# A change to a kernel

A Trainium2 kernel in raw Bass. Each change is traced through the code before it is run; then its result is given, and at the end why.

## The inputs

The reference program's inputs, by name, type and shape:

~~~text
x: float32 [8, 256, 128]
ctx_1024: float32 [8, 1601, 128]
mask_BxS2_bf0: bool [8, 1601]
g_xattn: float32 [1]
g_ffn: float32 [1]
L0_xattn_Wq: float32 [128, 1024]
L0_xattn_bq: float32 [1024]
L0_xattn_Wk: float32 [128, 1024]
L0_xattn_bk: float32 [1024]
L0_xattn_Wv: float32 [128, 1024]
L0_xattn_bv: float32 [1024]
L0_xattn_Wo: float32 [1024, 128]
L0_xattn_bo: float32 [128]
L0_ffn_W1: float32 [8, 128, 512]
L0_ffn_b1: float32 [8, 512]
L0_ffn_W2: float32 [8, 512, 128]
L0_ffn_b2: float32 [8, 128]
L0_ffn_Wr: float32 [128, 8]
L0_ffn_br: float32 [8]
~~~

## The kernel

This version passes the check below. Parts that the changes do not touch are left out, as marked.

~~~python
import concourse.bass as bass
from concourse import mybir
from contextlib import ExitStack
fp32 = mybir.dt.float32
bf16 = mybir.dt.bfloat16
i32 = mybir.dt.int32
u8 = mybir.dt.uint8
ALU = mybir.AluOpType
ACT = mybir.ActivationFunctionType
AX = mybir.AxisListType
P = 128
B, S, D = 8, 256, 128
SK = 1601
H, DK = 16, 64
E, F = 8, 512
# ... lines 16 to 18 left out
FC = F // P
# ... lines 20 to 25 left out
MASKED = -1e30 / SCALE
# ... lines 27 to 37 left out
EARLY = ((B - 1) * S - E * (P - 1) + P - 1) // P
# ... lines 39 to 42 left out
class Count:
    def __init__(self, engine, sem):
        self.engine, self.sem, self.base, self.n = engine, sem, 0, 0
    def up(self, instruction):
        instruction.then_inc(self.sem, 1)
        self.n += 1
    def wait(self):
        self.engine.wait_ge(self.sem, self.base + self.n)
    def enter(self, turn, each):
        self.fixed, self.base, self.n, self.each = self.base + self.n, self.base + self.n + turn * each, 0, each
    def leave(self, turns):
        assert self.n == self.each, (self.n, self.each)
        self.base, self.n = self.fixed + turns * self.each, 0
def settle(engine):
    engine.nop(nofuse=True)
def wait(engine, sem, value):
    if not isinstance(value, int) or value > 0:
        engine.wait_ge(sem, value)
def flamingo_layer(nc, x, ctx_in, mask, g_attn, g_ffn, wq, bq, wk, bk, wv, bv, wo, bo, w1, b1, w2, b2, wr, br, out):
    ctx = ExitStack()
    with ctx:
        def sb(name, shape, dt=fp32):
            return ctx.enter_context(nc.sbuf_tensor(name, shape, dt))
# ... lines 66 to 72 left out
        nat = sb("nat", [P, W1R * (F + FC)])
# ... lines 74 to 101 left out
        w_in = sb("w_in", [P, W2R * FC * D])
        wq_s, wk_s, wv_s = (w_in[:, i * H * DK:(i + 1) * H * DK] for i in range(3))
        wo_s = sb("wo_s", [P, PAIRS, D])
        B1_AT, W2_AT = F, F + FC
        PACK = W2_AT + FC * D
        packs = sb("packs", [P, E, PACK])
        w1_s = packs[:, :, 0:F]
        w2_s = packs[:, :, W2_AT:PACK].rearrange("p e (c d) -> p e c d", c=FC)
        wr_s = sb("wr_s", [P, E])
        NB = 3 * PAIRS + E * FC
        bias_rows = sb("bias_rows", [NB, P])
        bias_T = sb("bias_T", [P, NB])
        relu_b1 = sb("relu_b1", [P, E, FC])
        relu_col = sb("relu_col", [P, E, FC, E])
        others_p = sb("others_p", [P, E])
        ones_f = sb("ones_f", [P, E])
# ... lines 118 to 123 left out
        ident = sb("ident", [P, P])
        before = sb("before", [P, P], bf16)
# ... lines 126 to 153 left out
        rank = sb("rank", [P, QT, E])
        slot_f = sb("slot_f", [P, QT])
        slot_i = sb("slot_i", [P, QT], i32)
        iota_i = sb("iota_i", [P, 64], i32)
        e_less = sb("e_less", [P, E])
        next_row = sb("next_row", [P, E])
        region = sb("region", [P, E])
        pad_rows = sb("pad_rows", [P, PADS, ROW])
        steps_f = sb("steps_f", [1, B * QT])
        tile_f = sb("tile_f", [1, NTILES])
        early_e = sb("early_e", [1, E + 1])
        before_e = sb("before_e", [1, E])
        jump_late = sb("jump_late", [1, E])
        start_late = sb("start_late", [1, 1])
        count_1 = sb("count_1", [1, E])
        full_c = sb("full_c", [1, E, B * QT])
        tiles_e = sb("tiles_e", [1, E])
        tiles_to = sb("tiles_to", [1, E])
        jump = sb("jump", [1, E])
        passed = sb("passed", [1, NTILES, E])
        jumped = sb("jumped", [1, NTILES, E])
        tab_f = sb("tab_f", [1, 2, NTILES])
        tile_expert = sb("tile_expert", [1, NTILES], i32)
# ... lines 177 to 183 stand in the diff
        tile_out = sb("tile_out", [P, RING, D])
        tile_T = sb("tile_T", [P, 2, P])
        w1_now = nat[:, :].rearrange("p (r n) -> p r n", r=W1R)
        w2_now = w_in[:, :].rearrange("p (r n) -> p r n", r=W2R)
        hidden = sb("hidden", [P, 2, F])
        ps_s = [pb("ps_s0"), pb("ps_s1")]
        ps_t = [pb("ps_t0"), pb("ps_t1")]
        ps_o = pb("ps_o")
        ps_q = pb("ps_q")
        ps_kv = pb("ps_kv")
        ps_w = pb("ps_w")
        ps_lg = ps_w[:, 0:QT * E].rearrange("p (t e) -> p t e", e=E)
        ps_rk = ps_w[:, 0:QT * E].rearrange("p (t e) -> p t e", e=E)
        ps_ct = ps_w[:, QT * E:QT * E + E]
        ps_wvo, ps_blind = ps_w[:, 0:D], ps_w[:, S:S + QT * B]
        ps_mean, ps_y = ps_w[:, 0:P], ps_w[:, P:P + D]
        kv_banks, q_banks = [ps_t[0], ps_t[1], ps_o], [ps_q, ps_kv, ps_w]
# ... lines 201 to 207 stand in the diff
        ld_wq, ld_wk, ld_wv = ([sem(f"ld_w{n}{half}") for half in range(2)] for n in "qkv")
        ld_wo, ld_mask0, ld_x1 = sem("ld_wo"), sem("ld_mask0"), sem("ld_x_second")
        ld_bias, ld_small, ld_mask, ld_ffn = sem("ld_bias"), sem("ld_small"), sem("ld_mask"), sem("ld_ffn")
        ld_ctx = sem("ld_ctx")
        ident_ready, const_ready = sem("ident_ready"), sem("const_ready")
        tails_zero = sem("tails_zero")
        pool_chain, dve_chain = sem("pool_chain"), sem("dve_chain")
        biasT_done, biasT_ready = sem("biasT_done"), sem("biasT_ready")
        tg_ready, tgbo_ready = sem("tg_ready"), sem("tgbo_ready")
        xnorm_ready, ctxnow_ready = sem("xnorm_ready"), sem("ctxnow_ready")
        inT_done, inT_ready = sem("inT_done"), sem("inT_ready")
        first_cT_done, first_cT_ready = sem("first_cT_done"), sem("first_cT_ready")
        q_done, kv_done = sem("q_done"), sem("kv_done")
        k_kept, v_kept = sem("k_kept"), sem("v_kept")
        q_act = sem("q_act")
        k01_done, v01_done = sem("k01_done"), sem("v01_done")
        q_first, q_last = sem("q_first"), sem("q_last")
        scores_done, max_ready, exp_done = sem("scores_done"), sem("max_ready"), sem("exp_done")
        inv_ready, prob_ready = sem("inv_ready"), sem("prob_ready")
        probT_done, probT_kept = sem("probT_done"), sem("probT_kept")
        pv_done, oT_kept = sem("pv_done"), sem("oT_kept")
        wo_done, x2_ready = sem("wo_done"), sem("x2_ready")
# ... lines 230 to 240 left out
        empty_done, empty_kept, rest_done, rest_ready = (sem("empty_done"), sem("empty_kept"), sem("rest_done"),
# ... lines 242 to 247 left out
        tileT_done, tileT_kept = sem("tileT_done"), sem("tileT_kept")
        w1_early = sem("w1_early")
        w1_ready, w2_ready, h_done, h_kept = sem("w1_ready"), sem("w2_ready"), sem("h_done"), sem("h_kept")
# ... lines 251 to 254 left out
        def _(sp):
# ... lines 256 to 285 left out
            for e in range(E):
                sp.dma_start(w2_s[:, e], w2[e].rearrange("(c p) d -> p c d", p=P)).then_inc(ld_ffn, 16)
            sp.dma_start(b2_s[:, :], b2).then_inc(ld_ffn, 16)
# ... lines 289 to 294 left out
            sp.wait_ge(const_ready, CONSTS)
# ... lines 296 to 306 left out
                sp.dma_start(tile_in[:, k], sorted_rows[bass.ds(early_at[k], P), :]).then_inc(tile_loaded[k], 16)
            sp.wait_ge(table_ready, 1)
            for k in range(EARLY, RING):
                at = sp.value_load(tile_row[0:1, k:k + 1], min_val=0, max_val=PADROW)
                if k == EARLY:
                    sp.wait_ge(scattered, 16 * NT)
                sp.dma_start(tile_in[:, k], sorted_rows[bass.ds(at, P), :]).then_inc(tile_loaded[k], 16)
            with sp.Fori(1, NTILES // RING) as i:
                for r in range(RING):
                    at = sp.value_load(tile_row[0:1, bass.ds(i * RING + r, 1)], min_val=0, max_val=PADROW)
                    sp.wait_ge(out_stored[r], i * 16)
                    sp.dma_start(tile_in[:, r], sorted_rows[bass.ds(at, P), :]).then_inc(tile_loaded[r], 16)
            for r in range(RING):
                sp.wait_ge(out_stored[r], 16 * (TURNS + (r < EARLY)))
        @block.gpsimd
        def _(pool):
            g = nc.gpsimd
            n = Count(pool, pool_chain)
            n.up(g.memset(ident[:, :], 0.0))
            n.wait()
            g.affine_select(out=ident[:, :], in_=ident[:, :], compare_op=ALU.not_equal, fill=1.0, base=0,
                            pattern=[[-1, P]], channel_multiplier=1).then_inc(ident_ready, 1)
            n.up(g.memset(causal[:, :], 0.0))
            n.up(g.memset(ones_b[:, :], 1.0))
            n.up(g.memset(ones_f[:, :], 1.0))
            n.up(g.memset(eye[:, :, :], 0.0))
            n.wait()
            for c0 in (0, 2 * P):
                g.affine_select(out=causal[:, c0:c0 + P], in_=causal[:, c0:c0 + P], compare_op=ALU.is_ge,
                                fill=MASKED, base=0, pattern=[[-1, P]], channel_multiplier=1
                                ).then_inc(const_ready, 1)
            g.affine_select(out=before[:, :], in_=ones_b[:, :], compare_op=ALU.is_gt, fill=0.0, base=0,
                            pattern=[[1, P]], channel_multiplier=-1).then_inc(const_ready, 1)
            g.memset(mean_w[:, :], 1.0 / SK).then_inc(const_ready, 1)
            g.memset(ones_r[:, :], 1.0).then_inc(const_ready, 1)
            g.memset(relu_b1[:, :, :], 0.0).then_inc(const_ready, 1)
            n.up(g.iota(iota_i[:, :], pattern=[[1, 64]], base=0, channel_multiplier=0))
            g.iota(token_ids[:, :], pattern=[[P, NT]], base=0, channel_multiplier=1).then_inc(const_ready, 1)
            g.memset(early_e[:, :], 0.0).then_inc(const_ready, 1)
            n.wait()
            g.tensor_scalar(e_less[:, :], iota_i[:, 0:E], -1000.0, None, ALU.add).then_inc(const_ready, 1)
            g.tensor_scalar(region[:, :], iota_i[:, 0:E], float(CAP), None, ALU.mult).then_inc(const_ready, 1)
            g.tensor_scalar(next_row[:, :], iota_i[:, 0:E], float(CAP), None, ALU.mult).then_inc(const_ready, 1)
            g.tensor_scalar(tile_f[:, :], iota_i[0:1, 0:NTILES], 1.0, None, ALU.mult).then_inc(const_ready, 1)
            g.tensor_scalar(steps_f[:, :], iota_i[0:1, 0:B * QT], float(P), None, ALU.mult
# ... lines 352 to 364 stand in the diff
                    settle(pool)
                for t, (lo, hi) in enumerate(((0, P), (P, W3))):
                    g.tensor_scalar(prob[:, slot, lo:hi], prob[:, slot, lo:hi], row_inv[:, slot, t:t + 1], 1.0,
                                    ALU.mult, ALU.mult).then_inc(prob_ready, 1)
            def sum_context(b):
                pool.wait_ge(ld_ctx, 32 * b + 32)
                g.tensor_tensor(ctx_buf[:, 0:6, :], ctx_buf[:, 0:6, :], ctx_buf[:, 6:12, :], ALU.add
                                ).then_inc(half_summed, 1)
                pool.wait_ge(half_summed, b + 1)
                g.tensor_tensor(ctx_buf[:, 9:12, :], ctx_buf[:, 0:3, :], ctx_buf[:, 3:6, :], ALU.add
                                ).then_inc(csum_ready, 1)
            def residual_of(b):
                wait(pool, x2_ready, 2 * b)
                pool.wait_ge(ld_x[1], 16)
                pool.wait_ge(y_kept, b + 1)
                g.tensor_tensor(residual[:, :, :], x_nat[:, bass.ds(b * QT, QT), :],
                                tg_bo[:, None, :].to_broadcast([P, QT, D]), ALU.add).then_inc(base_ready, 1)
                g.tensor_tensor(blind_y[:, :, :], tg_mean[:, None, :].to_broadcast([P, QT, D]),
                                blind_col[:, bass.ds(b, 1), :].rearrange("p o t -> p (o t)")[:, :, None].to_broadcast(
                                    [P, QT, D]), ALU.mult).then_inc(blindy_ready, 1)
                pool.wait_ge(base_ready, b + 1)
                pool.wait_ge(blindy_ready, b + 1)
                g.tensor_tensor(residual[:, :, :], residual[:, :, :], blind_y[:, :, :], ALU.add
# ... lines 388 to 408 left out
                        if last:
                            pool.wait_ge(padded, 16 * (E + 1))
                        scatter(b - 1)
                    if first and j == 0:
                        sum_context(0)
            for j in range(SUMS):
                for h in range(2):
                    normalise(j, h, 2 * j + h)
            pool.wait_ge(tg_ready, 1)
            g.tensor_scalar(tg_bo[:, :], bo_all[:, :], tg[:, 0:1], None, ALU.mult).then_inc(tgbo_ready, 1)
            batch(0, first=True)
            with pool.Fori(1, B - 1) as b:
                batch(b)
            batch(B - 1, last=True)
            out_rows = out.rearrange("b s d -> (b s) d")
            def store(tile, r):
                pool.wait_ge(out_ready, tile + 1)
                settle(pool)
                g.indirect_dma_start(
                    out=out_rows, out_offset=bass.IndirectOffsetOnAxis(
                        ap=tile_in[:, r, 2 * D:ROW].bitcast(i32), axis=0),
                    in_=tile_out[:, r, :], in_offset=None, bounds_check=B * S - 1, oob_is_err=False
                ).then_inc(out_stored[r], 16)
# ... lines 432 to 440 stand in the diff
                    store(i * RING + EARLY + r, (EARLY + r) % RING)
        @block.scalar
        def _(act):
            s = nc.scalar
            def context_now(b):
                act.wait_ge(ld_c[1], 16 * (B - 1))
                wait(act, inT_done, b)
                s.activation(ctx_now[:, :, :], ctx_nat[:, bass.ds(b * QT, QT), :], ACT.Copy
                             ).then_inc(ctxnow_ready, 1)
            def keep_inT(b):
                act.wait_ge(inT_done, b + 1)
                s.activation(in_T[:, :], ps_q[:, :], ACT.Copy).then_inc(inT_ready, 1)
            def keep_q(p, j, bank=ps_q):
                act.wait_ge(q_done, p + 1)
                s.activation(q_T[:, j, :], bank[:, 0:S], ACT.Identity,
                             bias=bias_T[:, j:j + 1]).then_inc(q_act, 1)
            def keep_kv(p, j, bank=ps_kv):
                act.wait_ge(kv_done, p - 1)
                s.activation(k_T[:, j, :], bank[:, 0:S], ACT.Identity,
                             bias=bias_T[:, PAIRS + j:PAIRS + j + 1]).then_inc(k_kept, 1)
                s.activation(v_nat[:, :, j * P:(j + 1) * P],
                             bank[:, S:2 * S].rearrange("p (t n) -> p t n", t=QT), ACT.Copy).then_inc(v_kept, 1)
# ... lines 463 to 475 left out
            def keep_wvT(half):
                act.wait_ge(wvT_done, half + 1)
                s.activation(wv_T[:, half * (PAIRS // 2):(half + 1) * (PAIRS // 2), :],
# ... lines 479 to 589 left out
            def keep_tileT(tile, r):
                act.wait_ge(tileT_done, tile + 1)
                s.activation(tile_T[:, r % 2, :], ps_x[r % 2][:, 0:P], ACT.Copy).then_inc(tileT_kept, 1)
            def keep_hidden(tile, r):
                act.wait_ge(h_done, tile + 1)
                for c in range(FC):
# ... lines 596 to 614 left out
        def _(dve):
            v = nc.vector
            n = Count(dve, dve_chain)
            def inverse_root_step(step, a, y, t, final):
                n.wait()
                if step == 0:
                    n.up(v.tensor_scalar(y.bitcast(i32), a.bitcast(i32), -0.5, RS_MAGIC, ALU.mult, ALU.add))
# ... lines 622 to 625 left out
                else:
                    n.up(v.scalar_tensor_tensor(out=final if step == 9 else y, in0=t, scalar=1.5, in1=y,
                                                op0=ALU.add, op1=ALU.mult))
# ... lines 629 to 635 left out
            def norm_scales(lo, hi, step):
                if step == 0:
                    n.wait()
                    n.up(v.tensor_scalar(rs_a[:, lo:hi], mv[:, lo:hi, 1], EPS, None, ALU.add))
# ... lines 640 to 645 left out
            def normalise_x(b):
                wait(dve, inT_done, b)
                for t in range(QT):
                    i = b * QT + t
                    v.tensor_scalar(x_norm[:, t, :], x_nat[:, bass.ds(i, 1), :], rstd[:, bass.ds(i, 1)],
                                    nmr[:, bass.ds(i, 1)], ALU.mult, ALU.add).then_inc(xnorm_ready, 1)
            def mask_of(b):
                for lo, hi, keys in ((0, P, P), (P, W3, S)):
                    n.up(v.scalar_tensor_tensor(out=mask_now[:, lo:hi], in0=mask_all[:, bass.ds(b, 1), 0:keys],
                                                scalar=MASKED, in1=causal[:, lo:hi], op0=ALU.mult, op1=ALU.add))
                n.wait()
            def maximum(p, h, slot):
# ... lines 658 to 661 left out
                for t, (lo, hi) in enumerate(((0, P), (P, W3))):
                    v.tensor_tensor_reduce(out=masked[:, slot % 2, lo:hi], in0=ps_s[slot % 2][:, lo:hi],
                                           in1=mask_now[:, lo:hi], scale=-SCALE, scalar=FLOOR, op0=ALU.add,
# ... lines 665 to 678 left out
            def second_norm(b, step, bank=ps_w):
                a, y, t_ = rs_a[:, 0:QT], rs_y[:, 0:QT], rs_t[:, 0:QT]
                if step == 0:
# ... lines 682 to 684 left out
                    for t in range(QT):
                        v.scalar_tensor_tensor(out=rows[:, t, 0:D], in0=bank[:, t * D:(t + 1) * D],
                                               scalar=tg[:, 0:1], in1=residual[:, t, :], op0=ALU.mult, op1=ALU.add
# ... lines 688 to 698 left out
                elif step == 3:
                    n.wait()
                    n.up(v.tensor_scalar(a, mv2[:, :, 1], EPS, None, ALU.add))
                elif step < 14:
                    inverse_root_step(step - 4, a, y, t_, rstd2[:, :])
# ... lines 704 to 707 left out
                elif step == 15:
                    n.wait()
                    for t in range(QT):
                        v.tensor_scalar(rows[:, t, D:2 * D], rows[:, t, 0:D], rstd2[:, t:t + 1], nmr2[:, t:t + 1],
                                        ALU.mult, ALU.add).then_inc(rows_ready, 1)
            def choose(b, step):
                number = e_less[:, None, :].to_broadcast([P, QT, E])
                if step == 0:
                    dve.wait_ge(logits_done, b + 1)
                    n.up(v.tensor_tensor(logits[:, :, :], ps_lg, br_all[:, None, :].to_broadcast([P, QT, E]), ALU.add))
# ... lines 718 to 735 left out
            def place(b, step):
                if step == 0:
                    dve.wait_ge(rank_done, b + 1)
                    n.wait()
                    n.up(v.tensor_tensor(rank[:, :, :], ps_rk, next_row[:, None, :].to_broadcast([P, QT, E]), ALU.add))
                elif step == 1:
                    n.wait()
                    n.up(v.tensor_tensor(rank[:, :, :], rank[:, :, :], choice[:, :, :], ALU.mult))
                    n.up(v.tensor_tensor(next_row[:, :], next_row[:, :], ps_ct, ALU.add))
# ... lines 745 to 755 left out
            def bias_columns(step):
# ... lines 757 to 760 left out
                else:
                    n.wait()
                    v.tensor_tensor(relu_col[:, :, :, :], relu_b1[:, :, :, None].to_broadcast([P, E, FC, E]),
                                    eye[:, :, None, :].to_broadcast([P, E, FC, E]), ALU.mult).then_inc(col_ready, 1)
            def tiles_so_far(extra):
                n.up(v.scalar_tensor_tensor(out=count_1[:, :], in0=next_row[0:1, :], scalar=float(extra),
                                            in1=region[0:1, :], op0=ALU.add, op1=ALU.subtract))
# ... lines 768 to 784 left out
            def first_rows(k0, k1):
                n.up(v.scalar_tensor_tensor(out=tab_f[:, 1, k0:k1], in0=tile_f[:, 0:k1 - k0], scalar=float(P),
                                            in1=tab_f[:, 1, k0:k1], op0=ALU.mult, op1=ALU.add))
            def early_table(step):
# ... lines 789 to 791 left out
                elif step == 1:
                    n.up(v.tensor_tensor_scan(tiles_to[:, :], ones_r[0:1, 0:E], tiles_e[:, :], 0.0, ALU.mult, ALU.add))
                    n.up(v.tensor_scalar(jump[:, :], tiles_e[:, :], -float(P), float(CAP), ALU.mult, ALU.add))
# ... lines 795 to 797 left out
                elif step == 3:
                    jumps_of(0, EARLY)
                    n.up(v.tensor_scalar(before_e[:, :], before_e[:, :], float(EARLY), None, ALU.add))
# ... lines 801 to 808 left out
                elif step == 6:
                    n.up(v.tensor_scalar(tile_row[:, 0:EARLY], tab_f[:, 1, 0:EARLY], float(PADROW), None, ALU.min))
                    n.up(v.tensor_scalar(jump_late[:, :], jump_late[:, :], float(P), float(CAP), ALU.mult, ALU.add))
                elif step == 7:
                    v.engine_nop().then_inc(early_table_ready, 1)
            def late_table(step):
# ... lines 815 to 819 left out
                elif step == 2:
                    n.up(v.tensor_tensor_scan(tiles_to[:, :], ones_r[0:1, 0:E], tiles_e[:, :], 0.0, ALU.mult, ALU.add))
                    n.up(v.scalar_tensor_tensor(out=jump[:, :], in0=tiles_e[:, :], scalar=-float(P),
                                                in1=jump_late[:, :], op0=ALU.mult, op1=ALU.add))
# ... lines 824 to 831 left out
                elif step == 7:
                    n.up(v.tensor_scalar(tile_row[:, EARLY:NTILES], tab_f[:, 1, EARLY:NTILES], start_late[0:1, 0:1],
                                         float(PADROW), ALU.add, ALU.min))
# ... lines 835 to 847 left out
            def between(b, j, at, first, last):
# ... lines 849 to 861 left out
                    if here == 36:
                        sum_context(b + 1)
                    return
                if not last:
                    if here == 36:
                        sum_context(b + 1)
                    if 4 <= here < 20:
                        second_norm(b - 1, here - 4)
                    if 30 <= here < 36:
                        choose(b - 1, here - 30)
                    if 38 <= here < 42:
                        place(b - 1, here - 38)
                    return
                if here == 0:
                    n.wait()
                    v.tensor_copy(pad_at[:, :], next_row[0:1, :]).then_inc(pad_ready, 1)
                for step in LAST_NORM.get(here, ()):
                    second_norm(b - 1, step)
                for step in LAST_CHOOSE.get(here, ()):
                    choose(b - 1, step)
                for step in LAST_PLACE.get(here, ()):
                    place(b - 1, step)
                for step in LAST_TABLE.get(here, ()):
# ... lines 885 to 891 stand in the diff
                if 38 <= here < 38 + EARLY:
                    early_w2(here - 38)
            def batch(b, first=False, last=False):
                for j in range(PAIRS):
                    p = 8 * b + j
                    ahead = not (last and j >= PAIRS - AHEAD)
                    if j == 0 and not last:
                        normalise_x(b + 1)
                    if not (last and j >= PAIRS - SUMS):
                        fix_sums(p + SUMS, 2 * (j + SUMS) % SLOTS)
                        invert_sums(p + SUMS, 2 * (j + SUMS) % SLOTS)
                    for h in range(2):
                        if ahead:
                            maximum(p + AHEAD, h, (2 * (j + AHEAD) + h) % SLOTS)
                        between(b, j, h, first, last)
                    for h in range(2):
                        if not (last and j == PAIRS - 1):
                            keep_probT(p + 1, h, (2 * j + 2 + h) % SLOTS)
                        between(b, j, 2 + h, first, last)
                    between(b, j, 4, first, last)
                    between(b, j, 5, first, last)
                    if j == PAIRS - AHEAD - 1 and not last:
                        dve.wait_ge(max_ready, 4 * 8 * (b + 1))
# ... lines 915 to 929 left out
            dve.wait_ge(const_ready, 2)
            mask_of(0)
            dve.wait_ge(biasT_ready, 1)
            def first_q(j):
                dve.wait_ge(q_done, j + 1)
                v.tensor_scalar(q_T[:, j, :], q_banks[j % 3][:, 0:S], bias_T[:, j:j + 1], None, ALU.add
# ... lines 936 to 968 left out
            dve.wait_ge(const_ready, CONSTS)
# ... lines 970 to 972 left out
            dve.wait_ge(const_ready, CONSTS)
# ... lines 974 to 978 left out
            def weights_of(tile, r, part):
                if part == 0:
                    wait(dve, h_kept, FC * (tile - W1R + 1))
                    v.tensor_copy(w1_now[:, r % W1R, :], packs[:, bass.ds(expert, 1), 0:W2_AT]).then_inc(w1_ready, 1)
                else:
                    wait(dve, y2_done, tile - W2R + 1)
                    v.tensor_copy(w2_now[:, r % W2R, :], packs[:, bass.ds(expert, 1), W2_AT:PACK]
                                  ).then_inc(w2_ready, 1)
            def rest_to(tile, r, turn, expert):
                dve.wait_ge(tile_loaded[r], 16 * turn + 16)
                v.scalar_tensor_tensor(out=tile_in[:, r, 0:D], in0=rest_all[:, bass.ds(expert, 1), :],
                                       scalar=tg[:, 1:2], in1=tile_in[:, r, 0:D], op0=ALU.mult, op1=ALU.add
                                       ).then_inc(based, 1)
            def finish(tile, r):
                dve.wait_ge(y2_done, tile + 1)
                dve.wait_ge(based, tile + 1)
                v.scalar_tensor_tensor(out=tile_out[:, r, :], in0=ps_out[r % 2][:, 0:D], scalar=tg[:, 1:2],
                                       in1=tile_in[:, r, 0:D], op0=ALU.mult, op1=ALU.add).then_inc(out_ready, 1)
            def early_rest(tile):
                rest_to(tile, tile, 0, experts[tile])
            dve.wait_ge(rest_loaded, 16)
            for tile in range(2):
                early_rest(tile)
            for step in range(16):
                second_norm(B - 1, step, ps_q)
            early_rest(2)
# ... lines 1005 to 1024 stand in the diff
            weights_of(EARLY, EARLY, 1)
            early_rest(6)
            rest_to(EARLY, EARLY, 0, expert)
            with dve.Fori(0, TURNS) as i:
                for r in range(RING):
                    tile = i * RING + EARLY + r
                    expert = expert_of(tile + 1)
                    weights_of(tile + 1, EARLY + r + 1, 0)
                    finish(tile - 2, (EARLY + r - 2) % RING)
                    weights_of(tile + 1, EARLY + r + 1, 1)
                    rest_to(tile + 1, (EARLY + r + 1) % RING, i + (EARLY + r + 1) // RING, expert)
            for tile in range(MT - 2, MT):
                finish(tile, tile % RING)
        @block.tensor
        def _(pe):
            t_ = nc.tensor
            def mm(out_, lhsT, rhs, start=True, stop=True, loose=False):
                return t_.matmul(out_, lhsT, rhs, start=start, stop=stop, skip_group_check=loose)
            def input_transposes(b):
                pe.wait_ge(xnorm_ready, 2 * b + 2)
                pe.wait_ge(ctxnow_ready, b)
                all_q_kept(b - 1)
                for t in range(QT):
                    t_.transpose(ps_q[:, t * P:(t + 1) * P], x_norm[:, t, :], ident[:, :])
                for t in range(QT):
                    last = t_.transpose(ps_q[:, S + t * P:S + (t + 1) * P], ctx_now[:, t, :], ident[:, :])
# ... lines 1051 to 1059 left out
            def project_q(b, j):
# ... lines 1061 to 1065 left out
                mm(ps_q[:, 0:S], wq_s[:, j * P:(j + 1) * P], xT).then_inc(q_done, 1)
            def keys_and_values(j, bank):
                mm(bank[:, 0:S], wk_s[:, j * P:(j + 1) * P], cT)
                for t in range(QT):
                    last = mm(bank[:, S + t * P:S + (t + 1) * P], cT[:, t * P:(t + 1) * P],
                              wv_s[:, j * P:(j + 1) * P])
                last.then_inc(kv_done, 1)
            def project_kv(b, j):
# ... lines 1074 to 1076 left out
                keys_and_values(j, ps_kv)
            def first_k(j):
                mm(kv_banks[j][:, 0:S], wk_s[:, j * P:(j + 1) * P], cT).then_inc(k01_done, 1)
            def first_v(j):
                for t in range(QT):
                    last = mm(ps_o[:, j * S + t * P:j * S + (t + 1) * P], cT[:, t * P:(t + 1) * P],
# ... lines 1083 to 1096 left out
            def first_q(j):
# ... lines 1098 to 1100 left out
                mm(q_banks[j % 3][:, 0:S], wq_s[:, j * P:(j + 1) * P], xT).then_inc(q_done, 1)
            def scores(p, j, b):
# ... lines 1103 to 1110 left out
                for t in range(QT):
                    for h in range(2):
                        mine = slice(h * DK, (h + 1) * DK)
                        last = mm(ps_s[h][:, t * P:t * S + (t + 1) * P - t * P], q_T[mine, j, t * P:(t + 1) * P],
                                  k_T[mine, j, 0:(t + 1) * P])
                last.then_inc(scores_done, 1)
            def transpose_probs(p, h, slot):
# ... lines 1118 to 1120 left out
                for i in range(3):
                    last = t_.transpose(ps_t[slot % 2][:, i * P:(i + 1) * P], prob[:, slot, i * P:(i + 1) * P],
                                        ident[:, :])
                last.then_inc(probT_done, 1)
            def values(p, j):
# ... lines 1126 to 1128 left out
                for t in range(QT):
                    for h in range(2):
                        slot = (2 * j + h) % TSLOTS
                        last = mm(ps_o[h * DK:(h + 1) * DK, t * P:S],
# ... lines 1133 to 1135 left out
            def output_projection(b):
                wait(pe, slots_ready, b)
                pe.wait_ge(y_kept, b + 1)
                for c in range(PAIRS):
                    if c >= PAIRS - 2:
                        pe.wait_ge(oT_kept, 8 * b + c + 1)
                    for t in range(QT):
                        last = mm(ps_w[:, t * P:(t + 1) * P], o_T[:, c, t * P:(t + 1) * P], wo_s[:, c, :],
                                  start=c + t == 0, stop=c == PAIRS - 1, loose=True)
                last.then_inc(wo_done, 1)
            def norm_transposes(b, upto):
                pe.wait_ge(rows_ready, 2 * b + 2)
                wait(pe, y_kept, upto)
                for t in range(QT):
                    last = t_.transpose(ps_w[:, S + t * P:S + (t + 1) * P], rows[:, t, D:2 * D], ident[:, :])
                last.then_inc(x2T_done, 1)
            def router(b):
                pe.wait_ge(x2T_kept, b + 1)
                for t in range(QT):
                    last = mm(ps_lg[:, t, :], x2_T[:, t * P:(t + 1) * P], wr_s[:, :])
                last.then_inc(logits_done, 1)
            def ranks(b):
                pe.wait_ge(choice_ready, b + 1)
                mm(ps_rk[:, 0, :], before[:, :], choice_b[:, 0, :])
                mm(ps_rk[:, 1, :], before[:, :], choice_b[:, 1, :], stop=False)
                mm(ps_rk[:, 1, :], ones_b[:, :], choice_b[:, 0, :], start=False)
                mm(ps_ct, ones_b[:, :], choice_b[:, 0, :], stop=False)
                mm(ps_ct, ones_b[:, :], choice_b[:, 1, :], start=False).then_inc(rank_done, 1)
            def wv_transposes(half):
                wait(pe, wvT_kept, half)
                for i in range(PAIRS // 2):
                    c = half * (PAIRS // 2) + i
                    last = t_.transpose(ps_w[:, i * P:(i + 1) * P], wv_s[:, c * P:(c + 1) * P], ident[:, :])
                last.then_inc(wvT_done, 1)
            def wv_through_wo():
                pe.wait_ge(wvT_kept, 2)
                pe.wait_ge(ld_wo, 16)
                pe.wait_ge(blind_ready, 1)
                for c in range(PAIRS):
                    mm(ps_wvo, wv_T[:, c, :], wo_s[:, c, :], start=c == 0, stop=c == PAIRS - 1)
                for t in range(QT):
                    last = t_.transpose(ps_blind[:, t * B:(t + 1) * B], blind[:, t * P:(t + 1) * P], ident[0:B, 0:B])
                last.then_inc(wvo_done, 1)
            def mean_of(b):
                pe.wait_ge(ctx_sum_ready, b + 1)
                wait(pe, x2_ready, 2 * b)
                mm(ps_mean, ctx_sum[:, :], mean_w[:, :]).then_inc(mean_done, 1)
            def mean_through_wvo(b):
                pe.wait_ge(mean_kept, b + 1)
                mm(ps_y, ctx_mean[:, :], wvo[:, :]).then_inc(y_done, 1)
            def last_projection(c):
                b = B - 1
                if c == 0:
                    all_q_kept(b)
                pe.wait_ge(oT_kept, 8 * b + c + 1)
                for t in range(QT):
                    last = mm(ps_q[:, t * P:(t + 1) * P], o_T[:, c, t * P:(t + 1) * P], wo_s[:, c, :],
                              start=c + t == 0, stop=c == PAIRS - 1, loose=True)
# ... lines 1194 to 1211 stand in the diff
                wait(pe, tileT_kept, tile - 1)
                t_.transpose(ps_x[r % 2][:, 0:P], tile_in[:, r, D:2 * D], ident[:, :]).then_inc(tileT_done, 1)
            def batch(b, first=False, last=False):
                for j in range(PAIRS):
                    p = 8 * b + j
                    if not (last and j >= PAIRS - AHEAD):
                        scores(p + AHEAD, (j + AHEAD) % PAIRS, b + (j + AHEAD) // PAIRS)
                    for h in range(2):
                        if not (last and j == PAIRS - 1):
                            transpose_probs(p + 1, h, (2 * j + 2 + h) % SLOTS)
                    if not last and j > 0:
                        project_q(b + 1, j - 1)
                        project_kv(b + 1, j - 1)
                    if first and 2 <= j < 4:
                        wv_transposes(j - 2)
                    if first and j == 4:
                        wv_through_wo()
                    if j == (5 if first else 0 if last else 1):
                        if first:
                            pe.wait_ge(wvo_kept, 1)
                            pe.wait_ge(blind_kept, 1)
                        mean_of(b)
                    if j == (6 if first else 1 if last else 2):
                        mean_through_wvo(b)
                    if j == 6 and not first and not last:
                        ranks(b - 1)
                    if last:
                        if j == 2:
                            norm_transposes(b - 1, b + 1)
                        if j == 3:
# ... lines 1242 to 1249 stand in the diff
                    if last and j > 0:
                        last_projection(j - 1)
                    if j == 0 and not last:
                        input_transposes(b + 1)
                    if j == 3 and not first and not last:
                        norm_transposes(b - 1, b + 1)
                    if j == 4 and not first and not last:
                        router(b - 1)
                if last:
                    tile_transpose(0, 0)
                    last_projection(PAIRS - 1)
                elif first:
                    project_kv(b + 1, 7)
                    output_projection(b)
                    project_q(b + 1, 7)
                else:
# ... lines 1266 to 1276 stand in the diff
            pe.wait_ge(ld_wk[0], 16)
            first_k(0)
            pe.wait_ge(xnorm_ready, QT)
            for t in range(QT):
                last = t_.transpose(ps_s[1][:, t * P:(t + 1) * P], x_norm[:, t, :], ident[:, :])
            last.then_inc(inT_done, 1)
            first_k(1)
            pe.wait_ge(inT_ready, 1)
            first_q(0)
            pe.wait_ge(ld_wv[0], 16)
            first_v(0)
            scores(0, 0, 0)
            first_v(1)
            first_kv(2)
            first_q(1)
            first_kv(3)
            first_q(2)
            scores(1, 1, 0)
            first_kv(4)
            first_q(3)
            first_kv(5)
            first_q(4)
            scores(2, 2, 0)
# ... lines 1300 to 1303 left out
            pe.wait_ge(const_ready, CONSTS)
# ... lines 1305 to 1313 left out
            def first_product(tile, r, early=False):
# ... lines 1315 to 1319 left out
                wait(pe, h_kept, FC * (tile - 1))
                for c in range(FC):
                    last = mm(ps_h[r % 2][:, c * P:(c + 1) * P], w1_now[:, r % W1R, c * P:(c + 1) * P],
                              tile_T[:, r % 2, :])
                last.then_inc(h_done, 1)
            def second_product(tile, r):
                wait(pe, out_ready, tile - 1)
                for c in range(FC):
                    pe.wait_ge(h_kept, FC * tile + c + 1)
                    last = mm(ps_out[r % 2][:, 0:D], hidden[:, r % 2, c * P:(c + 1) * P],
                              w2_now[:, r % W2R, c * D:(c + 1) * D], start=c == 0, stop=c == FC - 1)
                last.then_inc(y2_done, 1)
            first_product(0, 0, True)
            tile_transpose(1, 1)
            for tile in range(1, EARLY):
                if tile == LN_AT:
                    norm_transposes(B - 1, B)
                first_product(tile, tile, True)
                if tile == LN_AT:
                    router(B - 1)
                if tile == LN_AT + 1:
                    ranks(B - 1)
                if tile < EARLY - 1:
                    tile_transpose(tile + 1, tile + 1)
                pe.wait_ge(w2_ready, tile)
                second_product(tile - 1, tile - 1)
            pe.wait_ge(w2_ready, EARLY)
            second_product(EARLY - 1, EARLY - 1)
            tile_transpose(EARLY, EARLY % RING)
            for tile in range(EARLY, MT):
                first_product(tile, tile % RING)
                tile_transpose(tile + 1, (tile + 1) % RING)
                if tile > EARLY:
                    pe.wait_ge(w2_ready, tile)
# ... lines 1354 to 1360 stand in the diff
LAST_PLACE = {27: (0, 1), 28: (2, 3)}
# ... lines 1362 to 1368 stand in the diff
        'L0_xattn_Wv', 'L0_xattn_bv', 'L0_xattn_Wo', 'L0_xattn_bo', 'L0_ffn_W1', 'L0_ffn_b1', 'L0_ffn_W2', 'L0_ffn_b2',
        'L0_ffn_Wr', 'L0_ffn_br']
def kernel(**inputs):
    import numpy as np
    import concourse.bacc as bacc
    from concourse.bass_utils import run_bass_kernel_spmd
    nc = bacc.Bacc("TRN2", target_bir_lowering=False, num_devices=1)
    arrays, args = {}, []
    for name in _INS:
        a = np.ascontiguousarray(inputs[name])
        arrays[f"in_{name}"] = a
        args.append(nc.dram_tensor(f"in_{name}", a.shape, mybir.dt.from_np(a.dtype), kind="ExternalInput").ap())
    result = nc.dram_tensor("out_0", (B, S, D), fp32, kind="ExternalOutput").ap()
    flamingo_layer(nc, *args, result)
    r = run_bass_kernel_spmd(nc, [arrays], core_ids=[0])
    return r.results[0]["out_0"]
~~~

## The check

Each version is built for the chip and then run in the instruction-level simulator with its race detector on. The run must end, and the outputs must be finite and agree with the reference within bounds. A version can fail by a data race, a semaphore race, a deadlock, NaN or inf, wrong values, a read of memory that it has not written, or a refusal by the build. The simulator fills memory that was never written with NaN and refuses most reads of bytes that still belong to an earlier tile. The race detector takes semaphore waits and drains, with what follows from them, as order. Queue order serves between TensorE's matmuls and transposes, except in the row-tile case below; on another engine it does not order a compute instruction's write after an earlier compute instruction's read, whatever the distance. It also counts as data races, when nothing orders them, two engines on one PSUM bank and 32-partition quadrant, reads included; two matmuls from different row tiles of one tiling mode into one bank and quadrant; and two Pool instructions in which different Q7 cores both read or both write the same 16 partitions, the cores being counted from each operand's start partition. A wait on an engine's compute instruction covers its earlier compute instructions. Most reads of SBUF or PSUM bytes last written under another tensor's name are refused, padding included.

## Change 1, to the kernel above

~~~diff
--- before.py
+++ after.py
@@ -177,7 +177,7 @@
         tile_row = sb("tile_row", [1, NTILES], i32)
         pad_at = sb("pad_at", [1, E], i32)
         b2_s = sb("b2_s", [E, D])
-        empty = sb("empty", [E, D])
+        empty = sb("empty", [P, D])
         rest = sb("rest", [E, D])
         rest_all = sb("rest_all", [P, E, D])
         tile_in = sb("tile_in", [P, RING, ROW])
@@ -201,7 +201,7 @@
         ps_x = ps_s
         ps_h = ps_t
         ps_out = [ps_o, ps_kv]
-        ps_c = ps_kv[0:E, 0:D]
+        ps_c = [ps_kv[g * QUAD:g * QUAD + E, 0:D] for g in range(P // QUAD)]
         ps_rest = ps_kv[0:E, D:2 * D]
         ld_x = [sem(f"ld_x{b}") for b in range(2)]
         ld_c = [sem(f"ld_c{b}") for b in range(2)]
@@ -352,13 +352,18 @@
                             ).then_inc(const_ready, 1)
             g.affine_select(out=eye[:, :, :], in_=eye[:, :, :], compare_op=ALU.not_equal, fill=1.0, base=0,
                             pattern=[[1, E], [-1, E]], channel_multiplier=0).then_inc(const_ready, 1)
-            g.affine_select(out=others_p[:, :], in_=ones_f[:, 0:E], compare_op=ALU.not_equal, fill=0.0, base=0,
-                            pattern=[[-1, E]], channel_multiplier=1).then_inc(const_ready, 1)
+            n.up(g.affine_select(out=others_p[:, :], in_=ones_f[:, 0:E], compare_op=ALU.not_equal, fill=0.0, base=0,
+                                 pattern=[[-1, E]], channel_multiplier=1))
             g.memset(ctx_buf[:, FULL, :], 0.0).then_inc(tails_zero, 1)
             pool.wait_ge(xnorm_ready, QT)
             n.up(g.memset(pad_rows[:, :, :], 0.0))
+            for q in range(QUAD, P, QUAD):
+                n.wait()
+                n.up(g.affine_select(out=others_p[:, :], in_=others_p[:, :], compare_op=ALU.not_equal, fill=0.0, base=-q,
+                                     pattern=[[-1, E]], channel_multiplier=1))
             n.wait()
             g.memset(pad_rows[:, :, 2 * D:ROW].bitcast(i32), NOBODY).then_inc(const_ready, 1)
+            g.memset(empty[:, :], 0.0).then_inc(const_ready, 1)
             def normalise(p, h, slot):
                 if h == 0:
                     pool.wait_ge(inv_ready, p + 1)
@@ -432,9 +437,11 @@
             for tile in range(SOON):
                 store(tile, tile)
             scatter(B - 1)
-            store(SOON, SOON)
-            for tile in range(SOON + 1, EARLY):
-                pool.wait_ge(h_done, tile + EARLY - SOON)
+            for tile in range(SOON, EARLY):
+                if tile == SOON:
+                    pool.wait_ge(tileT_done, EARLY + 1)
+                else:
+                    pool.wait_ge(h_done, tile + EARLY - SOON)
                 store(tile, tile)
             with pool.Fori(0, TURNS) as i:
                 for r in range(RING):
@@ -885,7 +892,9 @@
                     early_table(step)
                 if here == 6 * REST_AT - 1:
                     dve.wait_ge(empty_done, 1)
-                    v.tensor_tensor(empty[:, :], ps_c, b2_s[:, :], ALU.add).then_inc(empty_kept, 1)
+                    v.tensor_tensor(empty[0:E, :], ps_c[0], b2_s[:, :], ALU.add).then_inc(empty_kept, 1)
+                    for q in range(1, P // QUAD):
+                        v.tensor_copy(empty[q * QUAD:q * QUAD + E, :], ps_c[q]).then_inc(empty_kept, 1)
                 if here == 6 * REST_AT + 5:
                     dve.wait_ge(rest_done, 1)
                     v.tensor_tensor(rest[:, :], ps_rest, b2_s[:, :], ALU.add).then_inc(rest_ready, 1)
@@ -1005,20 +1014,18 @@
             dve.wait_ge(x2T_done, B)
             v.tensor_copy(x2_T[:, :], ps_w[:, S:2 * S]).then_inc(x2T_kept, 1)
             finish(0, 0)
+            finish(1, 1)
+            early_rest(3)
             for step in range(6):
                 choose(B - 1, step)
-            finish(1, 1)
-            early_rest(3)
+            finish(2, 2)
             for step in range(4):
                 place(B - 1, step)
-            finish(2, 2)
-            early_rest(4)
             for step in range(9):
                 late_table(step)
-                if step == 2:
-                    finish(3, 3)
-                if step == 5:
-                    finish(4, 4)
+            finish(3, 3)
+            early_rest(4)
+            finish(4, 4)
             early_rest(5)
             expert = expert_of(EARLY)
             weights_of(EARLY, EARLY, 0)
@@ -1194,18 +1201,20 @@
                 if c == PAIRS - 1:
                     last.then_inc(wo_done, 1)
             def rest_product():
-                pe.wait_ge(empty_kept, 1)
-                mm(ps_rest, others_p[0:E, :], empty[:, :]).then_inc(rest_done, 1)
-            def empty_product(e):
-                if e == 0:
+                pe.wait_ge(empty_kept, P // QUAD)
+                mm(ps_rest, others_p[:, :], empty[:, :]).then_inc(rest_done, 1)
+            def empty_products(half):
+                if half == 0:
                     pe.wait_ge(b1_ready, 1)
                     pe.wait_ge(col_ready, 1)
                     pe.wait_ge(ld_ffn, 16 * (E + 2))
                     pe.wait_ge(v_kept, 8 * B)
                 for c in range(FC):
-                    last = mm(ps_c, relu_col[:, e, c, :], w2_s[:, e, c, :], start=e + c == 0,
-                              stop=e + c == E + FC - 2)
-                if e == E - 1:
+                    for q in range(P // QUAD):
+                        e = half * (P // QUAD) + q
+                        last = mm(ps_c[q], relu_col[:, e, c, :], w2_s[:, e, c, :], start=half + c == 0,
+                                  stop=half == 1 and c == FC - 1)
+                if half == 1:
                     last.then_inc(empty_done, 1)
             def tile_transpose(tile, r):
                 pe.wait_ge(tile_loaded[r], 16 * (tile // RING) + 16)
@@ -1242,8 +1251,8 @@
                             router(b - 1)
                         if j == 4:
                             ranks(b - 1)
-                        for e in EMPTY_AT.get(j, ()):
-                            empty_product(e)
+                        if j < 2:
+                            empty_products(j)
                         if j == REST_AT:
                             rest_product()
                     values(p, j)
@@ -1266,11 +1275,16 @@
                     output_projection(b)
                     project_q(b + 1, 7)
                     project_kv(b + 1, 7)
+            def keep_busy(times):
+                for _ in range(times):
+                    t_.transpose(ps_q[:, 0:P], ident[:, :], ident[:, :])
             pe.wait_ge(ident_ready, 1)
+            keep_busy(9)
             pe.wait_ge(ld_c[0], 16)
             for t in range(QT):
                 last = t_.transpose(ps_s[0][:, t * P:(t + 1) * P], ctx_nat[:, t, :], ident[:, :])
             last.then_inc(first_cT_done, 1)
+            keep_busy(3)
             pe.wait_ge(ld_bias, 16 * 4)
             t_.transpose(ps_w[:, 0:NB], bias_rows[:, :], ident[0:NB, 0:NB]).then_inc(biasT_done, 1)
             pe.wait_ge(first_cT_ready, 1)
@@ -1354,7 +1368,6 @@
                     second_product(tile - 1, (tile - 1) % RING)
             pe.wait_ge(w2_ready, MT)
             second_product(MT - 1, (MT - 1) % RING)
-EMPTY_AT = {0: (0, 1, 2), 1: (3, 4), 2: (5, 6), 3: (7,)}
 REST_AT = 4
 LAST_NORM = {0: (0,), 1: (1,), 2: (2, 3), 3: (4, 5), 4: (6, 7), 5: (8, 9), 6: (10, 11), 7: (12, 13), 8: (14,), 9: (15,)}
 LAST_CHOOSE = {21: (0, 1), 22: (2, 3), 23: (4, 5)}
@@ -1362,7 +1375,8 @@
 LAST_TABLE = {29: (0, 1), 30: (2, 3), 31: (4, 5), 32: (6, 7)}
 HALF = H * DK // 2
 LN_AT = 3
-SOON = 2
+SOON = 3
+QUAD = 32
 CONSTS = 16
 PER_BATCH = 37
 _INS = ['x', 'ctx_1024', 'mask_BxS2_bf0', 'g_xattn', 'g_ffn', 'L0_xattn_Wq', 'L0_xattn_bq', 'L0_xattn_Wk', 'L0_xattn_bk',
~~~

### Trace

1. The hunks in order.
- `empty` grows from [E, D] to [P, D].
- `ps_c` becomes four views of `ps_kv`, at partitions 0, 32, 64 and 96, eight partitions each.
- Pool: `others_p` moves from `const_ready` to the pool chain, three more `affine_select`s follow, and a memset of `empty` increments `const_ready`.
- Pool tail: the early stores are regrouped, with a new wait on `tileT_done`.
- DVE: four evacuations into `empty`, each incrementing `empty_kept`.
- DVE tail: `finish` and `early_rest` are reordered around `choose`, `place` and `late_table`.
- PE: `empty_products(half)` and a K=128 `rest_product`.
- PE: calls at j = 0 and 1.
- PE: `keep_busy` transposes into `ps_q`.
- Constants: `EMPTY_AT` removed, `SOON = 3`, `QUAD = 32`.

2. Does `empty` cost space? The SBUF allocator reserves a tensor's row on all partitions, 512 bytes before and after. No growth.

3. Is `CONSTS = 16` still exact? Increments: causal 2, `before` 3, `mean_w` 4, `ones_r` 5, `relu_b1` 6, `token_ids` 7, `early_e` 8, `e_less` 9, `region` 10, `next_row` 11, `tile_f` 12, `steps_f` 13, `eye` 14, `pad_rows` 15, `empty` 16. One left, one came, and the last one is the new memset. Nobody can pass `CONSTS` before it.

4. Is `others_p` complete and ordered when PE reads it? The first select zeroes p = e. Then q = 32, 64, 96 with `base=-q` zero p = q + e, each behind `n.wait()` on the one before. The first trip's wait also covers the first select and the `pad_rows` memset. The final `n.wait()` stands before the `NOBODY` memset, so `const_ready` 15 already implies all four selects. All operands start at partition 0, so each Q7 core stays on its own partitions. PE passes `pe.wait_ge(const_ready, CONSTS)` before the batches.

5. The four accumulators. `e = half * 4 + q`: half 0 gives experts 0 to 3 in quadrants 0 to 3, half 1 gives 4 to 7. `start=half + c == 0` occurs once per quadrant (half 0, c 0), and `stop` at half 1, c 3. Four groups are open together in one bank, so could one `start` erase another's bits? The Trainium skill's PSUM page makes the clearing per bank and 32-partition quadrant, so groups in different quadrants are independent; it closes there. Each output has M = 8 and fits its quadrant.

Is an output at partition 96 legal? The skill's TensorE page names 0/32/64/96 as the column tile starts. K is 128 throughout, so every product spans all rows and no two row tiles meet in a quadrant.

6. Who else holds `ps_kv` then? Half 0 waits `v_kept, 8 * B`, which covers ACT's last reads of the bank. In the last batch `project_kv` is not called. `last.then_inc(empty_done, 1)` sits on the last matmul of half 1 and covers the earlier ones. DVE waits `empty_done` at here = 23 and reads all four views. PE writes `ps_rest` into the same bank only after `empty_kept` reaches 4, after the last copy, so there is no bank conflict.

7. The value. `relu_col[:, e, c, :]` is nonzero only in column e, so quadrant q holds rows q and q + 4 and zeros elsewhere. Summed over quadrants the rows give each expert once; `b2_s` is added in quadrant 0 only. `others_p` drops row e' in all four quadrants for column e'. The product is again the sum over the other experts.

Rows 8 to 31 of each quadrant meet ones in `others_p`; are they written? `g.memset(empty[:, :], 0.0)` wrote them under the same name, and DVE writes its rows only after its own `CONSTS` wait. Zero times one, no NaN.

DVE operands: `tensor_tensor` has one PSUM and one SBUF input at partition 0; each copy reads and writes the same quadrant.

8. `rest_product` at j = 4 comes after DVE's here = 23 (j = 3, sixth place). Before that, of the empty products DVE needs only those issued at j = 0 and 1. The waits on `b1_ready`, `col_ready` and `ld_ffn` stay at j = 0. No cycle.

9. `keep_busy` writes `ps_q` 9 + 3 times after `ident_ready`. The next printed use of that bank is `first_q(0)` through `q_banks[0]`, a PE write later in the same queue. Its readers wait `q_done` first. Parts of ACT's and DVE's early code are left out, but no printed line touches `ps_q` earlier. Source `ident` is complete at `ident_ready`.

10. EARLY = (1792 - 1016 + 127) // 128 = 7. DVE tail: finish 0, finish 1, rest 3, choose, finish 2, place, late_table, finish 3, rest 4, finish 4, rest 5. Does each `finish(k)` have `based` k + 1? Rests 0, 1, 2 precede; rest 3 precedes finish 3; rest 4 directly precedes finish 4. Yes.

11. Can DVE and PE lock? PE tile 3: `norm_transposes`, product, `router`, then `second_product(2)`, which needs `out_ready` 1 from finish 0. That finish needs y2 1, produced at tile 1, and stands behind DVE's `x2T_done` wait, which `norm_transposes` meets before `second_product(2)`. `choose` needs `logits_done` from `router`, free of finish 2. Then finish 2 needs y2 3 from tile 3. PE tile 4 runs `ranks` after `choice_ready`, giving `place` its `rank_done`. `second_product(4)` needs `out_ready` 3, finish 2: done. `second_product(5)` needs finish 3, now after `late_table`. A left-out `late_table` line might wait on PE, but the printed steps use `next_row`, which `place` finishes. Finish 4 needs y2 5, obtained at tile 5. No cycle in the printed lines.

12. Did the removed interleaving order anything? Old finish 3, at step 2, waited y2 4 and `based` 4, both resting on work before `place`; it ordered no table step. Old finish 4, at step 5, waited y2 5, whose PE wait on `out_ready` 3 reached only to finish 2, again before the table. The table chain therefore rests on its `n.wait()`s, partly left out and unmodified.

13. Pool tail. `store(2)` before the scatter needs `out_ready` 3, which finish 2 gives without the scatter. `scatter(B - 1)` then follows `place`. Tile 3 waits `tileT_done` 8: transposes 0 to 6 give 7, `tile_transpose(EARLY, ...)` gives the eighth. That needs tile 7 loaded, hence `table_ready` and `scattered`, both before this wait; it needs no `out_stored`. `second_product(6)` before it needs `out_ready` 5, finish 4. Closed.

Then tiles 4, 5, 6 wait `h_done` 8, 9, 10, that is, products 7, 8, 9. With RING just above EARLY, which `(EARLY + r + 1) // RING` suggests, products 8 and 9 reuse slots freed by stores 0 and 1 (or 0 alone), and the next transpose needs at most slot 2, all stored before the scatter. A larger RING needs fewer. Tile 5's and 6's `out_ready` come from the DVE loop, which needs those same loads.

14. Slot reuse: SP still waits `out_stored[r]` before reloading `tile_in`, and `tile_out` reuse follows through `tile_loaded` and `based`. No new race.

15. Forecast: no fault found. The riskiest new access is PE's read of all 128 rows of `empty`, closed by the memset counted in `CONSTS` together with `pe.wait_ge(empty_kept, P // QUAD)`. The left-out `late_table` waits and the builder's view of an output at partition 96 keep some doubt. The version should pass.

Verdict before the run: it passes the check (chance of passing: 86 in 100).

### Result

The version passed the check.

## Why change 1 passed

A near version failed with a data race:

~~~text
RaceCondition: Serialization hazard (Pool instruction with Q7 core 2 reading SBUF partitions 32-47 then Pool instruction with Q7 core 0 reading SBUF partitions 32-47): the earlier instruction is Pool instruction #27 and engine Pool is only synchronized with Pool instructions through #19 when the current instruction issues; two Q7 cores both reading, or both writing, the same 16 SBUF partitions at the same time can corrupt data and hang the Pool engine (seen on trn2 hardware). Make the Pool engine wait for the earlier instruction's completion before it issues the current one.
Earlier instruction:
[cut]
~~~

From that version to this one:

~~~diff
--- before.py
+++ after.py
@@ -331,5 +331,4 @@
             n.up(g.memset(ones_f[:, :], 1.0))
             n.up(g.memset(eye[:, :, :], 0.0))
-            n.up(g.memset(empty[:, :], 0.0))
             n.wait()
             for c0 in (0, 2 * P):
@@ -354,12 +353,16 @@
             g.affine_select(out=eye[:, :, :], in_=eye[:, :, :], compare_op=ALU.not_equal, fill=1.0, base=0,
                             pattern=[[1, E], [-1, E]], channel_multiplier=0).then_inc(const_ready, 1)
-            for q in range(0, P, QUAD):
-                g.affine_select(out=others_p[q:q + QUAD, :], in_=ones_f[q:q + QUAD, 0:E], compare_op=ALU.not_equal,
-                                fill=0.0, base=0, pattern=[[-1, E]], channel_multiplier=1).then_inc(const_ready, 1)
+            n.up(g.affine_select(out=others_p[:, :], in_=ones_f[:, 0:E], compare_op=ALU.not_equal, fill=0.0, base=0,
+                                 pattern=[[-1, E]], channel_multiplier=1))
             g.memset(ctx_buf[:, FULL, :], 0.0).then_inc(tails_zero, 1)
             pool.wait_ge(xnorm_ready, QT)
             n.up(g.memset(pad_rows[:, :, :], 0.0))
+            for q in range(QUAD, P, QUAD):
+                n.wait()
+                n.up(g.affine_select(out=others_p[:, :], in_=others_p[:, :], compare_op=ALU.not_equal, fill=0.0, base=-q,
+                                     pattern=[[-1, E]], channel_multiplier=1))
             n.wait()
             g.memset(pad_rows[:, :, 2 * D:ROW].bitcast(i32), NOBODY).then_inc(const_ready, 1)
+            g.memset(empty[:, :], 0.0).then_inc(const_ready, 1)
             def normalise(p, h, slot):
                 if h == 0:
@@ -1375,5 +1378,5 @@
 SOON = 3
 QUAD = 32
-CONSTS = 19
+CONSTS = 16
 PER_BATCH = 37
 _INS = ['x', 'ctx_1024', 'mask_BxS2_bf0', 'g_xattn', 'g_ffn', 'L0_xattn_Wq', 'L0_xattn_bq', 'L0_xattn_Wk', 'L0_xattn_bk',
~~~

The easiest place to break was the build of `others_p` on Pool, where a zero is needed at partitions e, 32 + e, 64 + e and 96 + e.

The near version cut the work by quadrant: `others_p[q:q + QUAD, :]` from `ones_f[q:q + QUAD, 0:E]`. Q7 cores are counted from each operand's start partition (a rule of the check). At q = 32 core 0 therefore reads partitions 32-47. An earlier Pool instruction starting at partition 0 reads those same partitions with core 2, and no wait stands between. That is the message's pair. The earlier one is likely the `eye` select directly before the loop, since the q = 0 slice reaches only partitions 0-31; the message does not name it.

This version selects over `others_p[:, :]`, always from partition 0, and moves the diagonal with `base=-q`. Core k then keeps the same partitions in every one of these selects. Because each of the three later passes reads what the pass before it wrote, `n.wait()` stands before each of those three.

The memset of `empty` increments `const_ready`. The matmul over all 128 rows therefore meets zeros in the rows that DVE never writes.

The trace in hindsight. The forecast was right. Step 4 decided it: "All operands start at partition 0, so each Q7 core stays on its own partitions" is what the near version lacked. Step 5 closed the four open groups by quadrant.



Some steps rested on unseen lines. Step 7's "only after its own `CONSTS` wait" and step 4's "before the batches" depend on where the left-out batch calls stand. Step 9 depends on early code left out, steps 11 and 12 on left-out `late_table` lines, and step 13 on an inferred RING.

The run settles the two stated doubts for build and simulator: outputs at partition 96 are accepted, and the `late_table` order holds. It settles nothing about the chip.

To carry over. When a Pool instruction is cut into partition slices, recount the Q7 cores from each operand's start partition and look for an earlier unwaited Pool instruction in which a different core reads the same 16 partitions that this one reads, or writes the same 16 that this one writes. A full-height form starting at partition 0 with a shifted `base` keeps the cores aligned, but its in-place passes need a wait between them.
